# A change to a kernel

A Trainium2 kernel in raw Bass. Each change is traced through the code before it is run; then its result is given, and at the end why.

## The inputs

From the reference program:

~~~python
kernel_name = 'mk_macaron_d1_jaxref_r8_037da5'
~~~

The reference program's inputs, by name, type and shape:

~~~text
L0_attn_hidden_states: float32 [16, 256, 128]
L0_attn_W_qkv: float32 [128, 512]
L0_attn_W_g: float32 [128, 256]
L0_attn_W_proj: float32 [256, 128]
L0_attn_decay: float32 [8]
L0_ffn_Wq: float32 [128, 128]
L0_ffn_bq: float32 [128]
L0_ffn_Wk: float32 [128, 128]
L0_ffn_bk: float32 [128]
L0_ffn_Wv: float32 [128, 128]
L0_ffn_bv: float32 [128]
L0_ffn_Wo: float32 [128, 128]
L0_ffn_bo: float32 [128]
L0_ffn_router_w: float32 [128, 1]
L0_ffn_router_b: float32 [1]
L0_ffn_W1: float32 [4, 128, 512]
L0_ffn_b1: float32 [4, 512]
L0_ffn_W2: float32 [4, 512, 128]
L0_ffn_b2: float32 [4, 128]
L0_ffn_ln1_g: float32 [128]
L0_ffn_ln1_b: float32 [128]
L0_ffn_ln2_g: float32 [128]
L0_ffn_ln2_b: float32 [128]
~~~

## The kernel

This version passes the check below. Parts that the changes do not touch are left out, as marked.

~~~python
import numpy as np
import concourse.bass as bass
from concourse import mybir
from contextlib import ExitStack
FP32 = mybir.dt.float32
FP32R = mybir.dt.float32r
INT32 = mybir.dt.int32
BF16 = mybir.dt.bfloat16
ALU = mybir.AluOpType
ACT = mybir.ActivationFunctionType
AX = mybir.AxisListType
P = 128
BATCH, SEQ, DM = 16, 256, 128
TT = SEQ // P
LN_EPS = 1e-5
NH, HD = 16, 8
GROUPS, GH = 4, 4
NE, DFF = 4, 512
CHUNKS = NE * DFF // P
CPE = DFF // P
SCALE = HD ** -0.5
RH, RK, RV, RGROUPS = 8, 16, 32, 4
QK_DIM, V_DIM, SCALE_BASE, GN_EPS = 128, 256, 512.0, 1e-5
MAGIC = 0x5F3759DF
TILE = 256
TILES = BATCH + NE - 1
SEEN = 11
# ... lines 28 to 34 stand in the diff
RING = 8
ROW = 2 * DM + 1
XT_RING = 9
VC = 32
PAIR = GH * VC + VC // 2
def ffn_selectors():
    sel = np.zeros((P, GROUPS, 4, P), np.float32)
    for g in range(GROUPS):
        for j in range(GH):
            for d in range(HD):
                p = (g * GH + j) * HD + d
                for kind, parts in enumerate(((0, 1), (2,), (0, 2), (1,))):
                    for part in parts:
                        sel[p, g, kind, 32 * j + HD * part + d] = 1.0
# ... lines 49 to 60 left out
def rotary_tables():
    f = np.float32
    half = QK_DIM // 2
# ... lines 64 to 66 left out
    inv_freq = f(1.0) / f(10000.0) ** (np.arange(half, dtype=f) / f(half))
    angle = pos[:, None] * inv_freq[None, :]
    sin, cos = np.sin(angle), np.cos(angle)
    sign = np.tile(np.array([-1.0, 1.0], f), half)[:, None]
# ... lines 71 to 74 left out
def constants():
# ... lines 76 to 84 left out
    tile_rows = np.tile(np.arange(TILES, dtype=np.float32) * TILE, (P, 1))
# ... lines 86 to 92 left out
def packed(A):
    A = dict(A)
    columns = A.pop("W_qkv").T
    A["W_qkv"] = np.concatenate([spread_heads(columns[0:QK_DIM]), spread_heads(columns[QK_DIM:2 * QK_DIM]), columns[2 * QK_DIM:]], 0).T
    A["Wo"] = pair_heads(A["Wo"])
    A["w_att"] = np.concatenate([A.pop(n) for n in ("Wq", "Wk", "Wv", "Wo")], 1)
    A["bias_rows"] = np.concatenate([A.pop("b1").reshape(CHUNKS, P), A.pop("bq")[None], A.pop("bk")[None], pair_heads(A["bv"])[None]], 0)
    A["vecs"] = np.concatenate([A.pop(n).reshape(-1) for n in ("bv", "bo", "ln1_g", "ln1_b", "ln2_g", "ln2_b", "router_w", "router_b")])
    return A
def wait(eng, sem, value):
    if isinstance(value, int) and value <= 0:
        return
    eng.wait_ge(sem, value)
def build(nc, A):
    ctx = ExitStack()
    with ctx:
        def sb(name, shape, dt=FP32):
            return ctx.enter_context(nc.sbuf_tensor(name, shape, dt))
        def sem(name):
            return ctx.enter_context(nc.semaphore(name))
        xs = sb("xs", [P, BATCH, TT, DM])
        rows = sb("rows", [P, BATCH, TT, ROW])
        x1_all, resid, row_token = rows[:, :, :, 0:DM], rows[:, :, :, DM:2 * DM], rows[:, :, :, 2 * DM:ROW]
        stage = rows[:].rearrange("p b t c -> p (b t c)")[:, 0:2048]
# ... lines 117 to 119 left out
        n_tok = n_row + TILES + NE
# ... lines 121 to 124 left out
        tile_rows, round_up = small[0:1, n_row:n_row + TILES], small[0:1, n_row + TILES:n_row + TILES + NE]
# ... lines 126 to 128 left out
        sel_att = small[:, P + 1:n_att]
        eidx = small[:, n_att:n_tri].rearrange("p (t e) -> p t e", t=TT)
        ident_r = sb("ident_r", [P, P], FP32R)
# ... lines 132 to 142 stand in the diff
        bv_b, bo_b, g1_b, b1_b, g2_b, b2_b, rw_b = (vecs[:, n * P:(n + 1) * P] for n in range(7))
        rb_b = vecs[:, 7 * P:7 * P + 1]
        eps_col = sb("eps_col", [P, 1])
# ... lines 146 to 149 left out
        s_nat = sb("s_nat", [P, TT, DM])
        sT = sb("sT", [P, SEQ])
        qk = sb("qk", [P, 2, SEQ])
# ... lines 153 to 167 left out
        token_bufs = sb("token_bufs", [P, 9, TT, DM])
        y1, n1, xt1, rprod = (token_bufs[:, n] for n in range(4))
        bv_rep = token_bufs[:, 8, 0, :]
        probs_flat = probs[:].rearrange("p r t q -> p (r t q)")
        xs_flat = xs[:].rearrange("p b t d -> p (b t d)")
# ... lines 173 to 179 stand in the diff
        pos_f = sb("pos_f", [P, TT, NE])
        pos_all = sb("pos_all", [P, BATCH, TT], INT32)
        tick = sb("tick", [1, 128])
        tl_i = sb("tl_i", [1, 2, NE], INT32)
        tl_f = sb("tl_f", [1, 2, NE])
        tl_g = sb("tl_g", [1, 3, TILES])
        tl_r = sb("tl_r", [1, 2, TILES])
        tile_at = sb("tile_at", [1, 2, TILES], INT32)
        te_i = sb("te_i", [1, 2, NE], INT32)
        te_f = sb("te_f", [1, 2, NE])
        te_g = sb("te_g", [1, 3, EARLY])
        te_r = sb("te_r", [1, 2, EARLY])
# ... lines 192 to 194 left out
        later_rows = sb("later_rows", [1, TILES])
# ... lines 196 to 214 left out
        wproj = sb("wproj", [P, 2, DM])
# ... lines 216 to 239 left out
        xt = [m.rearrange("p (t c) -> p t c", t=TT) for m in
# ... lines 241 to 248 left out
        x_mid = nc.dram_tensor("x_mid", (BATCH * SEQ, DM), FP32, kind="Internal").ap()
        w_pack = nc.dram_tensor("w_pack", (NE, P, PACK), FP32, kind="Internal").ap()
        decay_rows = nc.dram_tensor("decay_rows", (RH, P, 513), FP32, kind="Internal").ap()
        duo = [ctx.enter_context(nc.psum_tensor(f"duo{n}", [P, 1024], FP32)) for n in range(4)]
        bank = [duo[n // 2][:, (n % 2) * 512:(n % 2) * 512 + 512] for n in range(8)]
        score_duo, prob_duo = duo[0], duo[1]
        score_bank, prob_bank = bank[0:2], bank[2:4]
        pv_bank, bank_a, bank_b, bank_c = bank[4], bank[5], bank[6], bank[7]
        ld_x, ld_xs, ld_xr, ld_b, ld_a, ld_c = sem("ld_x"), sem("ld_xs"), sem("ld_xr"), sem("ld_b"), sem("ld_a"), sem("ld_c")
        wr_ready, rhi_ready, rlo_ps = sem("wr_ready"), sem("rhi_ready"), sem("rlo_ps")
        ld_w, ld_e, ld_r, ld_d, sel_ready = sem("ld_w"), sem("ld_e"), sem("ld_r"), sem("ld_d"), sem("sel_ready")
        set_dve, set_pe, set_act, set_pool, set_prow, set_scr = sem("set_dve"), sem("set_pe"), sem("set_act"), sem("set_pool"), sem("set_prow"), sem("set_scr")
        prep_ln, ln1, ln2 = sem("prep_ln"), sem("ln1"), sem("ln2")
        seed = {"ln2": sem("seed_ln2")}
        neg_mean = {"prep": sem("neg_mean_prep"), "ln1": sem("neg_mean_ln1")}
        ln_sem = {"prep": prep_ln, "ln1": ln1, "ln2": ln2}
        sT_ps, sT_ready = sem("sT_ps"), sem("sT_ready")
        qk_ps, hi_ready, lo_ready = sem("qk_ps"), sem("hi_ready"), sem("lo_ready")
        v_ps, v_ready, va_ready, vb_ready = sem("v_ps"), sem("v_ready"), sem("va_ready"), sem("vb_ready")
        resid_ready, last_scaled = sem("resid_ready"), sem("last_scaled")
        ex_ps, ex_ready = sem("ex_ps"), sem("ex_ready")
        score_ps, max_done, m_ps, q2_ready = sem("score_ps"), sem("max_done"), sem("m_ps"), sem("q2_ready")
        prob_ps, exp_done, pv_done = sem("prob_ps"), sem("exp_done"), sem("pv_done")
        un_ready, att_ps, att_ready = sem("un_ready"), sem("att_ps"), sem("att_ready")
        attT_ps, attT_ready, wo_ps, y1_ready = sem("attT_ps"), sem("attT_ready"), sem("wo_ps"), sem("y1_ready")
        x1_ready, router, pos_ps, pos_ready, sorted_out = sem("x1_ready"), sem("router"), sem("pos_ps"), sem("pos_ready"), sem("sorted_out")
# ... lines 275 to 283 stand in the diff
        rqk_ps, rot_ready, rqk_ready, heads_ready = sem("rqk_ps"), sem("rot_ready"), sem("rqk_ready"), sem("heads_ready")
        rv_ps, rv_ready, z_ps, th_ready, gz_ready = sem("rv_ps"), sem("rv_ready"), sem("z_ps"), sem("th_ready"), sem("gz_ready")
        rs_ps, ret_ready, ro_ps = sem("rs_ps"), sem("ret_ready"), sem("ro_ps")
        oT_ready, on_ps, sq_ready, on_ready = sem("oT_ready"), sem("on_ps"), sem("sq_ready"), sem("on_ready")
        yr_ready, yT_ps, yT_ready, pr_ps, xr_done = sem("yr_ready"), sem("yT_ps"), sem("yT_ready"), sem("pr_ps"), sem("xr_done")
# ... lines 289 to 307 left out
        def slots(first, last):
            return range(first, last + 1)
        def at(b, base):
            return bass.ds(b - base, 1)
# ... lines 312 to 315 left out
        def is_last(b, base):
            return isinstance(b, int) and b == base + BATCH - 1
        def drained(i, base):
# ... lines 319 to 324 stand in the diff
            return pv_bank if k < EARLY else bank[4 + k % 2]
        def heads_bank(b):
            return bank[5] if final(b) else bank[6]
        def tokens_bank(b):
            return bank[4] if final(b) else bank[6]
        def output_bank(b):
            return (bank[7] if b == BATCH - 3 else bank[2]) if late(b) else bank[4]
        @block.sync
        def _(sp):
            xv = A["x"].rearrange("b (t p) d -> p b t d", p=P)
            sp.dma_start(xs[:, 0:2], xv[:, 0:2]).then_inc(ld_x, 16)
            sp.dma_start(bias_rows, A["bias_rows"]).then_inc(ld_b, 16)
            sp.dma_start(small[:], A["c_small"]).then_inc(ld_b, 16)
            sp.dma_start(w_att[:].rearrange("p n d -> p (n d)"), A["w_att"]).then_inc(ld_a, 16)
# ... lines 339 to 344 stand in the diff
            sp.dma_start(sinT[:].rearrange("p a t -> p (a t)"), A["c_sin"]).then_inc(ld_r, 16)
            sp.dma_start(wqkv[:], A["W_qkv"]).then_inc(ld_r, 16)
            sp.dma_start(wg[:], A["W_g"]).then_inc(ld_r, 16)
            sp.dma_start(wproj[:], A["W_proj"].rearrange("(a p) d -> p a d", p=P)).then_inc(ld_r, 16)
            sp.dma_start(dec[:, 0:1], A["decay"].rearrange("(h a) -> h a", a=1)).then_inc(ld_r, 16)
            sp.wait_ge(set_zero, 2)
            def clear_rows(n):
# ... lines 352 to 371 stand in the diff
            def experts(ph):
                first = ph * TILES
                def row_of(k):
# ... lines 375 to 377 left out
                def load_x(k):
                    n = first + k
                    wait(sp, yo_out[(n - XT_RING) % 3], 32 * ((n - XT_RING) // 3 + 1))
# ... lines 381 to 383 left out
                    if k == EARLY:
                        sp.wait_ge(sorted_out, (ph + 1) * 16 * (BATCH - SEEN) * TT)
                    sp.dma_start(xt[k % XT_RING], x_sorted[ph][bass.ds(row, TILE), :].rearrange("(t p) c -> p t c", p=P)).then_inc(xt_in[n % XT_RING], 16)
                def load_w(k):
                    n = first + k
                    wait(sp, up_ps, 4 * (n - 2))
# ... lines 390 to 397 stand in the diff
                    load_w(k)
                for k in range(3, EARLY):
                    load_x(k)
                    load_w(k)
                sp.wait_ge(tiles_ready, (ph + 1) * TILE_STEPS)
                load_x(EARLY)
                load_w(EARLY)
                load_x(EARLY + 1)
                for k in range(EARLY + 1, TILES):
                    if k + 1 < TILES:
                        load_x(k + 1)
                    load_w(k)
                for n in range(3):
                    sp.wait_ge(yo_out[n], 32 * ((first + TILES - 1 - n) // 3 + 1))
            experts(0)
            xm = x_mid.rearrange("(b t p) d -> p b t d", t=TT, p=P)
# ... lines 414 to 420 stand in the diff
            pe.wait_ge(ld_b, N_LDB)
            pe.transpose(bank_a[:, 0:CHUNKS + 3], bias_rows, ident[0:CHUNKS + 3, 0:CHUNKS + 3]).then_inc(set_pe, 1)
            turn = {}
# ... lines 424 to 427 left out
            idle_turns(2, bank[3])
# ... lines 429 to 449 left out
            def expand(b, g):
# ... lines 451 to 453 left out
                for n in range(2):
                    half = o[:, n * SEQ:(n + 1) * SEQ]
                    pe.matmul(half, sel_r[:, g, 2 * n, :], qk_hi[:, n, :], start=True, stop=False)
                    last = pe.matmul(half, sel_r[:, g, 2 * n + 1, :], qk_lo[:, n, :], start=False, stop=True)
# ... lines 458 to 466 left out
            def score_burst(b, h, b2, h2, first, second, turned=None):
                if first:
# ... lines 469 to 471 left out
                if second:
                    if h2 % GH == 0:
                        pe.wait_ge(q2_ready, b2 * 4 + h2 // GH + 1)
                    if turned == 1:
                        pe.wait_ge(max_done, (b2 + 1) * (NH // 2))
                    wait(pe, exp_done, b2 * (NH // 2) + h2 // 2 - (1 if turned else 0))
                banks = score_bank if turned is not None and turned % 2 else prob_bank
                for t in range(TT):
                    for n in range(2):
                        if first:
# ... lines 482 to 484 left out
                    for n in range(2):
                        if second:
                            last = shifted_part(b2, h2 + n, t, banks)
# ... lines 488 to 496 left out
            def weigh_values(b, g):
# ... lines 498 to 504 left out
                half, second = g // 2, g % 2
                into = pv_bank[:, half * SEQ:(half + 1) * SEQ]
                for t in range(TT):
                    for j in range(GH):
                        first = P * second + VC * j
                        last = pe.matmul(into[32 * j:32 * j + 32, :], v_st[:, half, t, first:first + VC], probs[:, (g * GH + j) % RING, t, :],
                                         start=(t == 0 and not second), stop=(t == TT - 1 and second == 1), skip_group_check=True)
                last.then_inc(pv_done, 1)
            def att_to_tokens(b):
                pe.wait_ge(un_ready, b * 2 + 2)
                o = take("b", att_ready, b + 1)
                for t in range(TT):
                    for half in range(2):
                        last = pe.transpose(o[:, (2 * t + half) * P:(2 * t + half + 1) * P], att_un[:, half, t * P:(t + 1) * P], ident[:])
# ... lines 519 to 531 left out
            def position(b, base):
# ... lines 533 to 538 left out
                for t in range(TT):
                    last = pe.matmul(o, ones_b[:], counts[:, t, :].unsqueeze(1).to_broadcast([P, TT, NE]), start=False, stop=True, skip_group_check=True)
# ... lines 541 to 549 left out
            def tiles(ph):
                first, base = ph * TILES, ph * BATCH
                def x_to_dims(k):
                    n = first + k
                    pe.wait_ge(xt_in[n % XT_RING], 16 * (n // XT_RING + 1))
                    if k == 0:
# ... lines 556 to 562 stand in the diff
                def up(k):
                    n = first + k
# ... lines 565 to 574 stand in the diff
                        pe.wait_ge(early_ready, ph * EARLY_STEPS + 13)
                        pe.wait_ge(un_ready, 2 * (base + BATCH))
                    if k == EARLY:
                        pe.wait_ge(tiles_ready, (ph + 1) * TILE_STEPS)
                    e = pe.value_load(tile_at[0:1, 1, k:k + 1], min_val=0, max_val=NE - 1)
                    pe.wait_ge(h_ready, 4 * n + 4)
                    wait(pe, z_ready, n if k <= EARLY else n - 1)
                    for t in range(TT):
                        for c in range(CPE):
                            last = pe.matmul(sum_bank(k)[:, t * P:(t + 1) * P], hid[:, n % 2, c, t * P:(t + 1) * P],
                                             w2[:, bass.ds(e * CPE + c, 1), :], start=(c == 0), stop=(c == CPE - 1))
                    last.then_inc(down_ps, 1)
                return x_to_dims, up, down
            def experts(ph, attend):
                base = ph * BATCH
                x_to_dims, up, down = tiles(ph)
                attend(base + 16, slots(0, 4))
                if ph == 0:
                    pe.wait_ge(ld_e, N_LDE)
# ... lines 594 to 615 left out
                for k in range(5, TILES + 1):
                    if k + 1 < TILES:
                        x_to_dims(k + 1)
                    if k < TILES:
                        up(k)
                    down(k - 1)
            def phase(base):
# ... lines 623 to 625 left out
                def body(i, part=range(PAIRS)):
# ... lines 627 to 632 left out
                    for p in part:
# ... lines 634 to 642 left out
                        if isinstance(i, int) and i == base and p in FIRST_IDLE[base // BATCH]:
                            idle_turns(FIRST_IDLE[base // BATCH][p], bank[3] if p < 5 else pv_bank)
# ... lines 645 to 690 left out
            def retention():
# ... lines 692 to 706 left out
                def tokens_times(o, m):
                    for t in range(TT):
                        half, cols = o[:, t * SEQ:(t + 1) * SEQ], slice(t * P, (t + 1) * P)
# ... lines 710 to 732 left out
                def gates(b):
                    wait(pe, xr_done, b - 3)
                    tokens_times(bank[4], 2).then_inc(z_ps, 1)
# ... lines 736 to 762 left out
                def values(b):
                    pe.wait_ge(rot_ready, b * 2 + 2)
                    tokens_times(bank[5], 3).then_inc(rv_ps, 1)
# ... lines 766 to 771 left out
                def take_rounded(b):
                    pe.wait_ge(rhi_ready, b + 1)
                    pe.matmul(bank[7][:, 0:SEQ], minus_r[:], rt_hi[:], start=False, stop=True, skip_group_check=True).then_inc(rlo_ps, 1)
# ... lines 775 to 832 left out
            pe.wait_ge(yo_ready, TILES)
# ... lines 834 to 856 left out
        def _(act):
            act.preload_act_table_set("natural_log_exp_and_others")
            act.wait_ge(set_pe, 1)
            act.activation(bias_cols[:], bank_a[:, 0:CHUNKS + 3], ACT.Copy).then_inc(set_act, 1)
# ... lines 861 to 867 left out
            def out_sT(b):
                act.wait_ge(sT_ps, b + 1)
                wait(act, v_ps, b)
                act.activation(sT[:], bank_b[:, 0:SEQ], ACT.Copy).then_inc(sT_ready, 1)
# ... lines 872 to 877 left out
            def out_v(b):
                act.wait_ge(v_ps, b + 1)
                wait(act, vb_ready, b)
                act.activation(v_nat[:].rearrange("p a t d -> p t a d"), bank_b[:, 0:SEQ].rearrange("p (t a d) -> p t a d", t=TT, a=2), ACT.Copy).then_inc(v_ready, 1)
# ... lines 882 to 886 left out
            def shift_q(b, g):
                act.wait_ge(m_ps, b * 4 + g + 1)
                wait(act, prob_ps, (b - 1) * (NH // 2) + 2 * g + 2)
                act.activation(q2_st[:, g, :], (bank_a, bank_a, bank_c, bank_a)[g][:, 0:SEQ], ACT.Copy).then_inc(q2_ready, 1)
            def exp(b, h, turned=None):
# ... lines 892 to 894 left out
                duo_now = score_duo if turned is not None and turned % 2 else prob_duo
                act.activation(probs[:, h % RING:h % RING + 2, :, :], duo_now[:].rearrange("p (n t q) -> p n t q", n=2, t=TT),
                               ACT.Exp, scale=SCALE).then_inc(exp_done, 1)
            def out_pv(b, half):
                act.wait_ge(pv_done, b * GROUPS + 2 * half + 2)
                if half == 0:
                    wait(act, att_ps, b)
                act.activation(att_un[:, half, :], pv_bank[:, half * SEQ:(half + 1) * SEQ], ACT.Copy).then_inc(un_ready, 1)
            def out_attT(b, base):
                act.wait_ge(attT_ps, b + 1)
                wait(act, wo_ps, b)
                act.activation(attT[:], (bank_b if is_last(b, base) else bank_c)[:, 0:SEQ], ACT.Copy).then_inc(attT_ready, 1)
            def tiles(ph):
                first = ph * TILES
                def copy_x(k):
# ... lines 910 to 916 stand in the diff
                    for c in range(CPE):
                        act.wait_ge(up_ps, 4 * n + c + 1)
                        act.activation(hid[:, n % 2, c, :], bank[c][:, 0:SEQ], ACT.Relu,
                                       bias=wside[:, n % 3, c:c + 1]).then_inc(h_ready, 1)
                def normal(k):
                    n = first + k
                    act.wait_ge(ln2, n * 8 + 8)
                    wait(act, yo_ready, n - 1)
                    for t in range(TT):
                        last = act.activation(zn[:, n % 2, t, :], z[:, n % 3, t, :], ACT.Identity, bias=drop[:, n % 2, t:t + 1], scale=unit[:, n % 2, t:t + 1])
                    last.then_inc(zn_ready, 1)
                return copy_x, relu, normal
            def experts(ph, attend):
                base, first = ph * BATCH, ph * TILES
                copy_x, relu, normal = tiles(ph)
# ... lines 932 to 939 left out
                seeds(first, "ln2")
# ... lines 941 to 943 left out
                seeds(first + 1, "ln2")
# ... lines 945 to 947 left out
                for k in range(4, TILES + 2):
                    if k + 1 < TILES:
                        copy_x(k + 1)
                    seeds(first + k - 2, "ln2")
                    if k < TILES:
                        relu(k)
                    normal(k - 2)
            def phase(base):
                def body(i, part=range(PAIRS)):
                    for p in part:
# ... lines 958 to 988 left out
            def retention():
                act.wait_ge(x_back[0], 16)
                def out_tokens(b):
# ... lines 992 to 995 left out
                    act.activation(nrm, tokens_bank(b)[:].rearrange("p (t v) -> p t v", t=TT), ACT.Copy).then_inc(on_ready, 1)
                def gate_tanh(b):
                    act.wait_ge(z_ps, b + 1)
                    wait(act, gz_ready, b)
                    act.activation(tanh_z, bank[4][:].rearrange("p (t v) -> p t v", t=TT), ACT.Tanh, scale=0.5).then_inc(th_ready, 1)
                def out_gated(b):
                    act.wait_ge(yT_ps, b + 1)
                    wait(act, pr_ps, b)
                    act.activation(yT, output_bank(b)[:].rearrange("p (a t) -> p a t", a=2), ACT.Copy).then_inc(yT_ready, 1)
                def part_heads(b):
                    act.wait_ge(rqk_ready, b + 1)
                    wait(act, rs_ps, b * 2)
                    act.activation(q_heads[:], qk[:, 0, :], ACT.Copy).then_inc(heads_ready, 1)
                    for n in range(2):
                        act.activation(k_heads[:, n, :], qk[:, 1, :], ACT.Copy, scale=parity[:, n:n + 1]).then_inc(heads_ready, 1)
                def out_heads(b):
                    act.wait_ge(ro_ps, b * 2 + 2)
                    wait(act, on_ps, b)
                    act.activation(outT, heads_bank(b)[:].rearrange("p (a t) -> p a t", a=2), ACT.Copy).then_inc(oT_ready, 1)
                def out_values(b):
                    act.wait_ge(rv_ps, b + 1)
                    wait(act, ro_ps, b * 2)
                    act.activation(v_ret, bank[5][:].rearrange("p (t v) -> p t v", t=TT), ACT.Copy).then_inc(rv_ready, 1)
                def out_dims(b):
# ... lines 1020 to 1022 left out
                    act.activation(rt_hi[:], bank[7][:, 0:SEQ], ACT.Copy).then_inc(rhi_ready, 1)
                def out_rest(b):
                    act.wait_ge(rlo_ps, b + 1)
                    act.activation(rt_lo[:], bank[7][:, 0:SEQ], ACT.Copy).then_inc(rT_ready, 1)
# ... lines 1027 to 1072 left out
        def _(dve):
# ... lines 1074 to 1077 left out
            dve.memset(took_to[:, NE:NE + 1], float(EARLY * TILE)).then_inc(set_dve, 1)
            dve.memset(bv_rep, 1.0).then_inc(set_bv, 1)
            dve.wait_ge(ld_x, 16)
            def later_setup(part):
# ... lines 1082 to 1090 left out
                elif part == 4:
# ... lines 1092 to 1094 left out
                    dve.tensor_tensor(wv_cen[:].rearrange("p (h v) -> p h v", h=RH), wv_heads,
                                      wv_mean[:].unsqueeze(2).to_broadcast([P, RH, RV]), ALU.add).then_inc(set_dve, 1)
# ... lines 1097 to 1118 left out
            def layer_norm_end(b, which, part, src=None, dst=None):
# ... lines 1120 to 1124 left out
                dve.wait_ge(done, b * 8 + 4 + part)
# ... lines 1126 to 1131 left out
            def split_qk(b):
                for n in range(2):
# ... lines 1134 to 1136 left out
                    dve.scalar_tensor_tensor(qk_lo[:, n, :], bank_b[:, n * SEQ:(n + 1) * SEQ], bias_cols[:, CHUNKS + n:CHUNKS + n + 1],
                                             qk_hi[:, n, :].bitcast(FP32), ALU.add, ALU.subtract).then_inc(lo_ready, 1)
            def maximum(b, h):
# ... lines 1140 to 1143 left out
                rows = mx[:, g % 2, :, :].rearrange("p t (j c) -> p j t c", c=32)[:, j:j + 2, :, 3 * HD]
# ... lines 1145 to 1147 left out
            def normalize(b):
# ... lines 1149 to 1153 left out
                dve.tensor_tensor(att.rearrange("p t (n d) -> p (t n) d", d=HD), m[:, :, 0:HD],
                                  rsum[:].unsqueeze(2).to_broadcast([P, TT * NH, HD]), ALU.mult).then_inc(att_ready, 1)
# ... lines 1156 to 1163 left out
            def last_scale(b):
                s = ln_scratch["ln1"]
                dve.wait_ge(ln1, b * 8 + 4)
                for t in range(TT):
                    dve.scalar_tensor_tensor(n1[:, t, :], y1[:, t, :], s["mv"][:, t, 0:1], g1_b, ALU.subtract, ALU.mult).then_inc(last_scaled, 1)
# ... lines 1169 to 1212 left out
            def early_table(ph, n):
# ... lines 1214 to 1229 left out
                elif n in (6, 7, 8):
                    e = n - 6
                    step = dve.tensor_scalar(te_g[:, e, :], tile_rows[:, 0:EARLY], last[:, e:e + 1], jump[:, e:e + 1], ALU.is_ge, ALU.mult)
                elif n == 9:
                    step = dve.tensor_tensor(te_r[:, 0, :], tile_rows[:, 0:EARLY], te_g[:, 0, :], ALU.add)
                elif n == 10:
                    step = dve.tensor_tensor(te_r[:, 1, :], te_r[:, 0, :], te_g[:, 1, :], ALU.add)
                elif n == 11:
                    step = dve.tensor_tensor(tile_at[:, 0, 0:EARLY], te_r[:, 1, :], te_g[:, 2, :], ALU.add)
                elif n == 12:
                    step = dve.tensor_scalar(tile_at[:, 1, 0:EARLY], tile_at[:, 0, 0:EARLY], 12, None, ALU.logical_shift_right)
                elif n == 13:
                    step = dve.tensor_scalar(took_to[:, 1:NE], last[:, 0:NE - 1], float(EARLY * TILE), None, ALU.min)
                elif n == 14:
                    step = dve.tensor_tensor(took[:], took_to[:, 1:NE + 1], took_to[:, 0:NE], ALU.subtract)
                elif n == 15:
                    step = dve.scalar_tensor_tensor(skip[:, 0:NE - 1], took[:, 1:NE], float(REGION), took[:, 0:NE - 1], ALU.add, ALU.subtract)
                else:
                    step = dve.tensor_scalar(later_rows[:, 0:TILES - EARLY], tile_rows[:, 0:TILES - EARLY], took_to[:, 1:2], None, ALU.add)
                step.then_inc(early_ready, 1)
            def tile_table(ph, part):
                up_to, n_tiles = tl_i[:, 0, :], tl_i[:, 1, :]
                jump, last = tl_f[:, 0, :], tl_f[:, 1, :]
                slot, left = tile_rows[:, 0:TILES - EARLY], slice(EARLY, TILES)
                for n in part:
# ... lines 1255 to 1262 left out
                    elif n == 2:
                        step = dve.scalar_tensor_tensor(last, n_tiles, float(TILE), took[:], ALU.mult, ALU.subtract)
# ... lines 1265 to 1271 left out
                    elif n == 9:
                        step = dve.tensor_tensor(tl_r[:, 0, left], later_rows[:, 0:TILES - EARLY], tl_g[:, 0, left], ALU.add)
# ... lines 1274 to 1278 left out
                        step = dve.tensor_scalar(tile_at[:, 1, left], tile_at[:, 0, left], 12, None, ALU.logical_shift_right)
                    elif n == 13:
                        step = dve.tensor_scalar(tile_at[:, 1, left], tile_at[:, 1, left], NE - 1, None, ALU.min)
# ... lines 1282 to 1294 stand in the diff
                    dve.wait_ge(xb_ready, n + 1)
                    dve.tensor_tensor(z[:, n % 3], sum_bank(k)[:, 0:SEQ].rearrange("p (t d) -> p t d", t=TT), xb[:, n % 3], ALU.add).then_inc(z_ready, 1)
                    dve.wait_ge(z_ready, n + 1)
                    layer_norm(n, "ln2", lambda t: z[:, n % 3, t, :], None)
                    dve.wait_ge(ln2, n * 8 + 2)
                    layer_norm_moments(n, "ln2")
                def moments(k):
                    n = first + k
                    for part in range(4):
                        layer_norm_end(n, "ln2", part)
                def finish(k):
                    n = first + k
                    dve.wait_ge(zn_ready, n + 1)
                    dve.tensor_tensor(zn[:, n % 2], zn[:, n % 2], g2_b.unsqueeze(1).to_broadcast([P, TT, P]), ALU.mult).then_inc(zg_ready, 1)
# ... lines 1309 to 1318 stand in the diff
                add_ffn(0)
                attend(base + 17, slots(3, 4))
                moments(0)
                attend(base + 17, slots(5, 5))
                add_ffn(1)
# ... lines 1324 to 1326 left out
                moments(1)
                add_ffn(2)
                attend(base + 18, slots(1, 3))
                attend(base + 18, slots(4, 7))
                finish(0)
                moments(2)
                add_ffn(3)
# ... lines 1334 to 1347 stand in the diff
                def body(i, part=range(PAIRS)):
                    def x_tile(t):
                        return xs[:, at(i + 2, base), t, :]
                    for p in part:
# ... lines 1352 to 1405 left out
            def retention():
# ... lines 1407 to 1409 left out
                for m, w in enumerate((wqkv[:, 0:256], wqk_sw[:], wg[:], wv_cen[:])):
                    dve.wait_ge(wr_ready, m + 1)
                    dve.tensor_tensor(wr_lo[:, m, :], w, wr_hi[:, m, :].bitcast(FP32), ALU.subtract).then_inc(wr_ready, 1)
# ... lines 1413 to 1420 left out
                def normalized(b, t):
# ... lines 1422 to 1424 left out
                    dve.tensor_scalar(s_nat[:, t, :], xs[:, at(b, 0), t, :], mv_r[:, t, 0:1],
                                      rs["rln"]["v"][:, t:t + 1], ALU.subtract, ALU.mult).then_inc(rln, 1)
# ... lines 1427 to 1448 left out
                def add_output(b):
                    dve.wait_ge(pr_ps, b + 1)
                    xb = xs[:, at(b, 0), :, :]
                    dve.tensor_tensor(xb, output_bank(b)[:, 0:SEQ].rearrange("p (a t d) -> p a t d", a=1, t=TT), xb, ALU.add).then_inc(xr_done, 1)
# ... lines 1453 to 1527 left out
        def _(pool):
# ... lines 1529 to 1537 left out
            def fills():
                pool.memset(v_st[:], 0.0).then_inc(set_pool, 1)
                pool.wait_ge(set_pool, 2)
                for half in range(2):
                    last = pool.memset(v_place(half, slice(HD, HD + 1)), 1.0)
# ... lines 1543 to 1545 left out
                pool.memset(blank.rearrange("p (n c) -> p n c", c=ROW)[:, :, 2 * DM:ROW], 1.0).then_inc(set_zero, 1)
# ... lines 1547 to 1550 left out
            def wide(v):
                return v.unsqueeze(1).to_broadcast([P, TT, P])
# ... lines 1553 to 1573 left out
            def place_v(b, half):
                if half == 0:
                    pool.wait_ge(v_ready, b + 1)
                wait(pool, pv_done, (b - 1) * GROUPS + 2 + 2 * half)
                src = v_nat[:, half, :, :].rearrange("p t (a j d) -> p (t a) j d", a=2, j=GH)
                pool.tensor_tensor(v_place(half, slice(0, HD)), src, ones_wide[:, 0:GH, :].unsqueeze(1).to_broadcast([P, 2 * TT, GH, HD]), ALU.mult).then_inc((va_ready, vb_ready)[half], 1)
# ... lines 1580 to 1584 left out
            def route_product(b, base):
                pool.wait_ge(x1_ready, b * 2 + 2)
                wait(pool, router, (b - 1) * 8 + 2)
                pool.tensor_tensor(rprod[:].unsqueeze(1), x1_all[:, at(b, base), :, :],
                                   rw_b.unsqueeze(1).unsqueeze(1).to_broadcast([P, 1, TT, P]), ALU.mult).then_inc(router, 1)
            beats = [0]
            def beat():
                beats[0] += 1
                return pool.tensor_tensor(tick[:, beats[0]:beats[0] + 1], ones_wide[0:1, 0, 0:1], ones_wide[0:1, 0, 0:1], ALU.mult)
# ... lines 1594 to 1596 left out
            def sort_out(b, base, bursts=None):
# ... lines 1598 to 1600 left out
                beat()
                if b == base:
                    pool.wait_ge(rows_zero[b // BATCH], 16)
                    beat()
                for t in range(TT):
                    if bursts is not None:
                        pool.wait_ge(prob_ps, bursts + t)
# ... lines 1608 to 1613 stand in the diff
                        place_v(i, 0)
                    if live(i, base) and live(i - 4, base):
                        sort_out(i - 4, base, (i - 1) * (NH // 2) + 6)
                    if live(i + 2, base):
# ... lines 1618 to 1627 left out
                    elif live(i - 2, base):
                        rstd(i - 2, "ln1")
                        wait(pool, x1_ready, (i - 2) * 2)
                        normalise(i - 2, "ln1", lambda t: y1[:, t, :], lambda t: n1[:, t, :], i - 1 - base // BATCH)
                        make_x1(i - 2, base)
                        route_product(i - 2, base)
# ... lines 1634 to 1639 stand in the diff
                        pool.wait_ge(tokens_set, 1)
                    if live(i - 3, base) and not live(i + 1, base):
                        sort_out(i - 3, base)
# ... lines 1643 to 1658 stand in the diff
                                                yo[:, n % 3, t, :], None, bounds_check=BATCH * SEQ - 1, oob_is_err=False).then_inc(yo_out[n % 3], 16)
                return add_b2, deliver
            def experts(ph, attend):
                base = ph * BATCH
                add_b2, deliver = tiles(ph)
                add_b2(0)
                attend(base + 16)
                add_b2(1)
                add_b2(2)
                attend(base + 17)
                add_b2(3)
                attend(base + 18)
# ... lines 1671 to 1677 stand in the diff
                    done, start, src, eps = {"rln": (rln, b * 8 + 4, mv_r[:, :, 1], eps_ln[:]),
                                             "gn": (gn, b * 5 + 1, ssq[:], eps_gn[:])}[which]
                    pool.wait_ge(done, start)
# ... lines 1681 to 1683 left out
                def gated(b):
# ... lines 1685 to 1687 left out
                    pool.tensor_tensor(y_ret, nrm, rows[:, at(b, 0), :, 0:SEQ], ALU.mult).then_inc(yr_ready, 1)
                def add_rotated(b):
                    pool.wait_ge(rot_ready, b * 2 + 2)
                    wait(pool, heads_ready, b * 3)
                    pool.tensor_tensor(qk[:], rot_a, rot_b, ALU.add).then_inc(rqk_ready, 1)
# ... lines 1693 to 1720 left out
INPUTS = {
# ... lines 1722 to 1724 left out
    "L0_ffn_router_b": "router_b", "L0_ffn_W1": "W1", "L0_ffn_b1": "b1", "L0_ffn_W2": "W2", "L0_ffn_b2": "b2",
    "L0_ffn_ln1_g": "ln1_g", "L0_ffn_ln1_b": "ln1_b", "L0_ffn_ln2_g": "ln2_g", "L0_ffn_ln2_b": "ln2_b",
}
def kernel(**inputs):
# ... lines 1729 to 1736 left out
    aps["out"] = nc.dram_tensor("out", (BATCH, SEQ, DM), FP32, kind="ExternalOutput").ap()
# ... lines 1738 to 1740 left out
~~~

## The check

Each version is built for the chip and then run in the instruction-level simulator with its race detector on. The run must end, and the outputs must be finite and agree with the reference within bounds. A version can fail by a data race, a semaphore race, a deadlock, NaN or inf, wrong values, a read of memory that it has not written, or a refusal by the build. The simulator fills memory that was never written with NaN and refuses most reads of bytes that still belong to an earlier tile. The race detector takes semaphore waits and drains, with what follows from them, as order. Queue order serves between TensorE's matmuls and transposes, except in the row-tile case below; on another engine it does not order a compute instruction's write after an earlier compute instruction's read, whatever the distance. It also counts as data races, when nothing orders them, two engines on one PSUM bank and 32-partition quadrant, reads included; two matmuls from different row tiles of one tiling mode into one bank and quadrant; and two Pool instructions in which different Q7 cores both read or both write the same 16 partitions, the cores being counted from each operand's start partition. A wait on an engine's compute instruction covers its earlier compute instructions. Most reads of SBUF or PSUM bytes last written under another tensor's name are refused, padding included.

## Change 1, to the kernel above

~~~diff
--- before.py
+++ after.py
@@ -28,7 +28,8 @@
 EARLY = SEEN - NE + 1
 REGION = BATCH * SEQ
 ROWS = NE * REGION + 8 * P
-PACK = CPE + DM
+PACK = 2 * DFF + CPE + DM
+WHOLE = EARLY
 TILE_STEPS = 14
 EARLY_STEPS = 17
 PAIRS = NH // 2
@@ -132,11 +133,12 @@
         sel_r = sb("sel_r", [P, GROUPS, 4, P], FP32R)
         w_att = sb("w_att_sb", [P, 4, P])
         wq, wk, wv, wo = (w_att[:, n, :] for n in range(4))
-        wbuf = sb("wbuf", [P, 3, DFF])
+        wbuf = sb("wbuf", [P, 3, 2 * DFF], FP32R)
         wside = sb("wside", [P, 3, CPE + DM])
         w2 = sb("w2", [P, CHUNKS, P])
         dm = sb("dm", [P, RH, 384])
         dm_flat = dm[:].rearrange("p h n -> p (h n)")
+        w1_stage = dm_flat[:, 0:2048]
         bias_rows = dm_flat[0:CHUNKS + 3, 2048:2176]
         bias_cols = sb("bias_cols", [P, CHUNKS + 3])
         vecs = sb("vecs_sb", [P, 7 * P + 1])
@@ -173,7 +175,8 @@
         hid = xs_flat[:, 0:2048].rearrange("p (n c q) -> p n c q", n=2, c=CPE)
         xb = xs_flat[:, 2816:3584].rearrange("p (n t d) -> p n t d", n=3, t=TT)
         zn, yo = token_bufs[:, 4:6], token_bufs[:, 6:9]
-        x_dims = sb("x_dims", [P, 2, SEQ])
+        x_hi = sb("x_hi", [P, 2, SEQ], FP32R)
+        x_lo = sb("x_lo", [P, 2, SEQ], FP32R)
         tri_b = sb("tri_b", [P, P], BF16)
         ones_b = sb("ones_b", [P, P], BF16)
         counts = sb("counts", [P, TT, NE], BF16)
@@ -275,9 +278,9 @@
         early_ready, sorted_early = sem("early_ready"), sem("sorted_early")
         cnt_ps, tiles_ready, x_back, row_ready, tokens_set = sem("cnt_ps"), sem("tiles_ready"), [sem(f"x_back{n}") for n in range(2)], sem("row_ready"), sem("tokens_set")
         set_zero, rows_zero = sem("set_zero"), [sem(f"rows_zero{n}") for n in range(2)]
-        pk_out = sem("pk_out")
+        pk_hi, pk_ready, pk_half, pk_out = sem("pk_hi"), sem("pk_ready"), sem("pk_half"), sem("pk_out")
         xt_in, wt_in, yo_out = [sem(f"xt_in{n}") for n in range(XT_RING)], [sem(f"wt_in{n}") for n in range(3)], [sem(f"yo_out{n}") for n in range(3)]
-        xT_ps, xd_ready, xb_ready = sem("xT_ps"), sem("xd_ready"), sem("xb_ready")
+        xT_ps, xd_ready, xlo_ready, xb_ready = sem("xT_ps"), sem("xd_ready"), sem("xlo_ready"), sem("xb_ready")
         up_ps, h_ready, down_ps, z_ready, zn_ready, zg_ready, yo_ready = sem("up_ps"), sem("h_ready"), sem("down_ps"), sem("z_ready"), sem("zn_ready"), sem("zg_ready"), sem("yo_ready")
         rln, gn, set_bv, rsum_ready = sem("rln"), sem("gn"), sem("set_bv"), sem("rsum_ready")
         rT_ps, rT_ready = sem("rT_ps"), sem("rT_ready")
@@ -319,6 +322,8 @@
             return isinstance(i, int) and i == base + BATCH
         def ahead(i, base):
             return isinstance(i, int) and i < base
+        def lo_count(ph, k):
+            return ph * (TILES - WHOLE) + k - WHOLE + 1
         def rows_bank(k):
             return bank_c if k < EARLY else bank[6 + k % 2]
         def sum_bank(k):
@@ -339,6 +344,7 @@
             sp.dma_start(stage[:, 0:2048], A["c_sel_ffn"]).then_inc(ld_c, 16)
             sp.dma_start(vecs[:], A["vecs"].partition_broadcast(P)).then_inc(ld_w, 16)
             sp.dma_start(xs[:, 2:4], xv[:, 2:4]).then_inc(ld_xs, 16)
+            sp.dma_start(w1_stage.rearrange("p (e n) -> p e n", e=NE), A["W1"].rearrange("e d n -> d e n")).then_inc(ld_e, 16)
             sp.dma_start(w2[:].rearrange("p (e c) n -> p e c n", e=NE), A["W2"].rearrange("e (c p) n -> p e c n", p=P)).then_inc(ld_e, 16)
             sp.dma_start(xs[:, 4:BATCH], xv[:, 4:BATCH]).then_inc(ld_xr, 16)
             sp.dma_start(cosT[:].rearrange("p a t -> p (a t)"), A["c_cos"]).then_inc(ld_r, 16)
@@ -352,20 +358,25 @@
                 sp.dma_start(x_sorted[n].rearrange("(p n) c -> p (n c)", p=P).rearrange("p (n w) -> p n w", w=8 * ROW),
                              blank.unsqueeze(1).to_broadcast([P, ROWS // (8 * P), 8 * ROW])).then_inc(rows_zero[n], 16)
             for e in range(NE):
-                sp.dma_start(w_pack[e, :, CPE:PACK], A["b2"][e].partition_broadcast(P)).then_inc(pk_out, 16)
+                sp.dma_start(w_pack[e, :, 2 * DFF + CPE:PACK], A["b2"][e].partition_broadcast(P)).then_inc(pk_out, 16)
             sp.wait_ge(set_act, 1)
-            sp.dma_start(w_pack[:, :, 0:CPE].rearrange("e p n -> p e n"),
+            sp.dma_start(w_pack[:, :, 2 * DFF:2 * DFF + CPE].rearrange("e p n -> p e n"),
                          bias_cols[:, 0:CHUNKS].rearrange("p (e n) -> p e n", e=NE)).then_inc(pk_out, 16)
             sp.wait_ge(ld_r, 6 * 16)
             clear_rows(0)
+            sp.wait_ge(pk_ready, 1)
+            sp.dma_start(w_pack[0:2, :, 0:2 * DFF].rearrange("e p n -> p e n"), wbuf[:, 0:2, :].bitcast(FP32)).then_inc(pk_half, 16)
             sp.wait_ge(set_pe, 1)
             sp.wait_ge(set_prow, 1)
             sp.dma_start(decay_rows[:, :, 0:384], prow[:].unsqueeze(1).to_broadcast([RH, P, 384])).then_inc(set_scr, 16)
             sp.wait_ge(set_scr, 16)
+            sp.wait_ge(pk_ready, 2)
+            sp.dma_start(w_pack[2:4, :, 0:2 * DFF].rearrange("e p n -> p e n"), wbuf[:, 0:2, :].bitcast(FP32)).then_inc(pk_half, 16)
             for n, width in ((0, 256), (256, 128)):
                 moved = bass.AP(tensor=decay_rows.tensor, offset=P, ap=[[512, P], [P * 513, RH], [1, width]])
                 sp.dma_start(dm[:, :, n:n + width], moved).then_inc(ld_d, 16)
             clear_rows(1)
+            sp.wait_ge(pk_half, 32)
             sp.wait_ge(pk_out, 16 * (NE + 1))
             for n in range(2):
                 sp.wait_ge(rows_zero[n], 16)
@@ -390,8 +401,11 @@
                     wait(sp, h_ready, 4 * (n - 2))
                     wait(sp, xb_ready, n - 2)
                     e = expert_of(k)
-                    sp.dma_start(wbuf[:, n % 3, :], A["W1"][bass.ds(e, 1), :, :].rearrange("e d n -> d (e n)")).then_inc(wt_in[n % 3], 16)
-                    sp.dma_start(wside[:, n % 3, :], w_pack[bass.ds(e, 1), :, :].rearrange("e p n -> p (e n)")).then_inc(wt_in[n % 3], 16)
+                    if k < WHOLE:
+                        sp.dma_start(rows[:, n % 3, :, 0:256], A["W1"][bass.ds(e, 1), :, :].rearrange("e d (t m) -> d (e t) m", t=TT)).then_inc(wt_in[n % 3], 16)
+                    else:
+                        sp.dma_start(wbuf[:, n % 3, :].bitcast(FP32), w_pack[bass.ds(e, 1), :, 0:2 * DFF].rearrange("e p n -> p (e n)")).then_inc(wt_in[n % 3], 16)
+                    sp.dma_start(wside[:, n % 3, :], w_pack[bass.ds(e, 1), :, 2 * DFF:PACK].rearrange("e p n -> p (e n)")).then_inc(wt_in[n % 3], 16)
                 sp.wait_ge(early_ready, ph * EARLY_STEPS + 13)
                 for k in range(3):
                     load_x(k)
@@ -414,7 +428,7 @@
             sp.dma_start(xs[:, 0:2], xm[:, 0:2]).then_inc(x_back[0], 16)
             sp.dma_start(xs[:, 2:BATCH], xm[:, 2:BATCH]).then_inc(x_back[1], 16)
             experts(1)
-        N_LDB, N_LDE = 2 * 16, 16
+        N_LDB, N_LDE = 2 * 16, 2 * 16
         SET_ATT, SET_DVE = 6, 29
         @block.tensor
         def _(pe):
@@ -556,7 +570,11 @@
                         pe.wait_ge(y1_ready, base + BATCH - 1)
                     if k == EARLY:
                         pe.wait_ge(y1_ready, base + BATCH)
-                    wait(pe, xd_ready, n if k < EARLY else n - 1)
+                    held = k - 1 if k < EARLY else k - 2
+                    if held < WHOLE:
+                        wait(pe, xd_ready, first + held + 1)
+                    else:
+                        pe.wait_ge(xlo_ready, lo_count(ph, held))
                     for t in range(TT):
                         last = pe.transpose(rows_bank(k)[:, t * P:(t + 1) * P], xt[k % XT_RING][:, t, 0:DM], ident[:])
                     last.then_inc(xT_ps, 1)
@@ -565,10 +583,20 @@
                     if k == 0:
                         pe.wait_ge(exp_done, (base + BATCH) * PAIRS)
                     pe.wait_ge(wt_in[n % 3], 32 * (n // 3 + 1))
-                    pe.wait_ge(xd_ready, n + 1)
+                    if k < WHOLE:
+                        pe.wait_ge(xd_ready, n + 1)
+                    else:
+                        pe.wait_ge(xlo_ready, lo_count(ph, k))
                     for c in range(CPE):
                         wait(pe, h_ready, 4 * (n - 1) + c + 1)
-                        pe.matmul(bank[c][:, 0:SEQ], wbuf[:, n % 3, c * P:(c + 1) * P], x_dims[:, n % 2, :], start=True, stop=True).then_inc(up_ps, 1)
+                        o = bank[c][:, 0:SEQ]
+                        hi, lo = (wbuf[:, n % 3, m * DFF + c * P:m * DFF + (c + 1) * P] for m in range(2))
+                        if k < WHOLE:
+                            pe.matmul(o, rows[:, n % 3, c // 2, c % 2 * P:c % 2 * P + P], qk[:, n % 2, :], start=True, stop=True).then_inc(up_ps, 1)
+                        else:
+                            pe.matmul(o, lo, x_hi[:, n % 2, :], start=True, stop=False)
+                            pe.matmul(o, hi, x_lo[:, n % 2, :], start=False, stop=False)
+                            pe.matmul(o, hi, x_hi[:, n % 2, :], start=False, stop=True).then_inc(up_ps, 1)
                 def down(k):
                     n = first + k
                     if k == 0:
@@ -910,7 +938,7 @@
                     n = first + k
                     act.wait_ge(xT_ps, n + 1)
                     wait(act, up_ps, 4 * (n - 1))
-                    act.activation(x_dims[:, n % 2, :], rows_bank(k)[:, 0:SEQ], ACT.Copy).then_inc(xd_ready, 1)
+                    act.activation((qk if k < WHOLE else x_hi)[:, n % 2, :], rows_bank(k)[:, 0:SEQ], ACT.Copy).then_inc(xd_ready, 1)
                 def relu(k):
                     n = first + k
                     wait(act, down_ps, n - 1)
@@ -1282,13 +1310,11 @@
                     step.then_inc(tiles_ready, 1)
             def tiles(ph):
                 first = ph * TILES
-                def late_b2(k):
+                def split_x(k):
                     n = first + k
-                    dve.wait_ge(xt_in[n % XT_RING], 16 * (n // XT_RING + 1))
-                    dve.wait_ge(wt_in[n % 3], 32 * (n // 3 + 1))
-                    dve.wait_ge(z_ready, n - 2)
-                    dve.tensor_tensor(xb[:, n % 3], xt[k % XT_RING][:, :, 0:DM],
-                                      wside[:, n % 3, CPE:].unsqueeze(1).to_broadcast([P, TT, DM]), ALU.add).then_inc(xb_ready, 1)
+                    dve.wait_ge(xd_ready, n + 1)
+                    dve.wait_ge(up_ps, 4 * (n - 1))
+                    dve.tensor_tensor(x_lo[:, n % 2, :], rows_bank(k)[:, 0:SEQ], x_hi[:, n % 2, :].bitcast(FP32), ALU.subtract).then_inc(xlo_ready, 1)
                 def add_ffn(k):
                     n = first + k
                     dve.wait_ge(down_ps, n + 1)
@@ -1309,10 +1335,10 @@
                     wait(dve, yo_out[n % 3], 32 * (n // 3))
                     dve.wait_ge(zg_ready, n + 1)
                     dve.tensor_tensor(yo[:, n % 3], zn[:, n % 2], xt[k % XT_RING][:, :, DM:2 * DM], ALU.add).then_inc(yo_ready, 1)
-                return late_b2, add_ffn, moments, finish
+                return split_x, add_ffn, moments, finish
             def experts(ph, attend):
                 base = ph * BATCH
-                late_b2, add_ffn, moments, finish = tiles(ph)
+                split_x, add_ffn, moments, finish = tiles(ph)
                 attend(base + 16, slots(0, 5))
                 attend(base + 16, slots(6, 7))
                 attend(base + 17, slots(0, 2))
@@ -1334,14 +1360,14 @@
                 tile_table(ph, range(TILE_STEPS))
                 finish(1)
                 for k in range(5, TILES + 2):
+                    if WHOLE <= k + 1 < TILES:
+                        split_x(k + 1)
                     moments(k - 2)
                     if k <= TILES:
                         add_ffn(k - 1)
                     if k == 5:
                         finish(2)
                     finish(k - 2)
-                    if k < TILES:
-                        late_b2(k)
             def phase(base):
                 if base:
                     dve.tensor_copy(counts[:], start_counts)
@@ -1608,6 +1634,20 @@
                         beat()
                     pool.indirect_dma_start(x_sorted[b // BATCH], bass.IndirectOffsetOnAxis(pos_all[:, b - base, t:t + 1], 0),
                                             rows[:, b - base, t, :], None).then_inc(sorted_early if b - base < SEEN else sorted_out, 16)
+            PACK_AT = {1: (0, 0, 0), 2: (0, 1, 0), 3: (0, 0, 1), 4: (0, 1, 1), 6: (1, 0, 0), 7: (1, 1, 0), 8: (1, 0, 1), 9: (1, 1, 1)}
+            def pack(half, n, part):
+                whole = w1_stage[:, (2 * half + n) * DFF:(2 * half + n + 1) * DFF]
+                if part == 0:
+                    if n == 0 and half == 0:
+                        pool.wait_ge(ld_e, N_LDE)
+                    if n == 0 and half == 1:
+                        pool.wait_ge(pk_half, 16)
+                    pool.tensor_copy(wbuf[:, n, 0:DFF], whole).then_inc(pk_hi, 1)
+                else:
+                    pool.wait_ge(pk_hi, 2 * half + 2)
+                    last = pool.tensor_tensor(wbuf[:, n, DFF:2 * DFF], whole, wbuf[:, n, 0:DFF].bitcast(FP32), ALU.subtract)
+                    if n == 1:
+                        last.then_inc(pk_ready, 1)
             def phase(base):
                 def body(i):
                     if live(i, base):
@@ -1634,6 +1674,8 @@
                         own_row(i - 2, base)
                     if live(i, base):
                         place_v(i, 1)
+                    if i in PACK_AT:
+                        pack(*PACK_AT[i])
                     if i == 3:
                         pool.wait_ge(sel_ready, 1)
                         pool.tensor_copy(row_token.bitcast(INT32), tokens.bitcast(INT32)).then_inc(tokens_set, 1)
@@ -1643,16 +1685,19 @@
                 return body
             def tiles(ph):
                 first = ph * TILES
-                def add_b2(k):
+                def add_b2(k, finished=None):
                     n = first + k
+                    if finished is not None:
+                        pool.wait_ge(yo_ready, first + finished + 1)
                     pool.wait_ge(xt_in[n % XT_RING], 16 * (n // XT_RING + 1))
                     pool.wait_ge(wt_in[n % 3], 32 * (n // 3 + 1))
                     wait(pool, z_ready, n - 2)
                     pool.tensor_tensor(xb[:, n % 3], xt[k % XT_RING][:, :, 0:DM], wide(wside[:, n % 3, CPE:]), ALU.add).then_inc(xb_ready, 1)
-                def deliver(k):
+                def deliver(k, awaited=False):
                     n = first + k
-                    pool.wait_ge(yo_ready, n + 1)
-                    beat()
+                    if not awaited:
+                        pool.wait_ge(yo_ready, n + 1)
+                        beat()
                     home = x_mid if ph == 0 else A["out"].rearrange("b s d -> (b s) d")
                     for t in range(TT):
                         pool.indirect_dma_start(home, bass.IndirectOffsetOnAxis(xt[k % XT_RING][:, t, 2 * DM:ROW].bitcast(INT32), 0),
@@ -1671,7 +1716,10 @@
                 add_b2(4)
                 deliver(0)
                 deliver(1)
-                for k in range(2, TILES):
+                for k in range(5, TILES):
+                    add_b2(k, k - 3)
+                    deliver(k - 3, True)
+                for k in range(TILES - 3, TILES):
                     deliver(k)
             def retention():
                 def rsqrt(which, b):
~~~

### Trace

1. The hunks, in order.
- PACK becomes 1024 + 4 + 128 = 1156, WHOLE = 8.
- `wbuf` becomes [P,3,1024] FP32R. `w1_stage` names `dm_flat[:,0:2048]`.
- `x_dims` becomes `x_hi`, `x_lo`, FP32R.
- Semaphores pk_hi, pk_ready, pk_half and xlo_ready appear, with `lo_count`.
- SP stages W1 on ld_e, moves the b2 and b1 columns of `w_pack`, writes hi/lo halves from `wbuf`, and branches `load_w` between `rows` and `wbuf`. N_LDE = 32.
- PE changes the bank wait in `x_to_dims` and uses one fp32 matmul or three FP32R matmuls in `up`.
- ACT copies to `qk` or `x_hi`.
- DVE drops `late_b2` and gains `split_x`.
- Pool gains `pack`, takes over every `add_b2`, and interleaves `deliver`.

2. Space: `wbuf` grows 6144 B and the x buffers 2048 B, so 8192 B per partition. Several allocations are in omitted lines, so the total cannot be formed; this remains a small open risk.

3. Can staging collide in `dm`? `w1_stage` is columns 0:2048 and bias_rows 2048:2176 of 3072. Pool waits ld_e 32 before its first read. The shifted decay DMAs into `dm` follow `sp.wait_ge(pk_ready, 2)`. That increment is on the last subtraction, n=1 of half 1, and covers the earlier Pool reads. No overlap remains.

4. Pool pack by hand. i=1 and 2 copy hi for experts 0 and 1 (pk_hi 1, 2). i=3 and 4 wait pk_hi 2 and subtract; the second raises pk_ready to 1. SP then sends `wbuf[:,0:2]` and raises pk_half to 16. At i=6 Pool waits pk_half 16 before overwriting slot 0. That closes both the DMA read and the earlier Pool subtraction reads. i=6,7 bring pk_hi to 4; i=8,9 wait for 4 and raise pk_ready to 2. The second pk_half increment depends on pk_ready 2, so it cannot satisfy the i=6 wait. In phase 1 the live body indices are near 16 and above, outside the keys 1 to 9. The copies and subtractions all start on partition 0, so each Q7 core keeps its own 16 partitions.

5. Can SP's new waits block Pool? `clear_rows(0)` is issued before the pk_ready wait, so `rows_zero[0]`, needed by sort_out(0) at i=4 ahead of pack, is already on its way. pk_half 16 needs only pk_ready 1. Decay and `clear_rows(1)` are later than before; beyond SP's own wait before experts, the needs for them are retention and phase 1. Readers of set_scr in omitted lines are unseen. Before experts SP waits pk_half 32, pk_out 80 (4 + 1 DMAs) and both rows_zero.

6. Do early W1 loads overwrite live `rows`? Slots 0, 1, 2, columns 0:256 hold x1 and resid of batches 0 to 2. Token column 256 is untouched. Batches 0 to 10 are scattered on `sorted_early`; later scatters read slots 11 to 15. `load_x(0)` reads sorted rows before `load_w(0)`; its exact early wait is in omitted lines 381 to 383, but the same completion is needed for its own read. Reuse is guarded by `up_ps, 4 * (n - 2)`: n=3 waits for 4, tile 0's four matmuls. For n=19, slot 1, retention and phase 1 have already consumed the old contents. W1 indexing: c=3 gives t=1, columns 128:256, original 384:512, as required. The writer and reader use the same tensor name.

7. Does `qk` conflict with attention? The printed `split_qk` reads bank_b and `qk_hi` and writes `qk_lo`; printed uses of `qk` belong to retention. Retention follows x_back, hence all of experts(0), and copy_x(0) of phase 1 follows retention's readers. Slot n%2 is released by up_ps 4(n-1).

8. PSUM bank waits. k=0: held=-1, so xd_ready >= first, as before. k=7 on bank_c waits first+7. k=8 on bank 6 waits first+7; k=9 on bank 7 waits first+8, the reader of tile 7. k=10 returns to bank 6 with held=8, xlo_ready >= ph*11+1, so the DVE read is finished. DVE itself waits xd_ready n+1, so ACT and DVE never read that bank together. k=18 waits lo_count(16) = ph*11+9. The count over k=8..18 is 11 per phase. The PSUM page of the Trainium skill asks for separation by bank and quadrant, reads included; these waits provide it.

9. Are x_lo and FP32R operands sound? `split_x` has one PSUM and one SBUF tensor input and writes SBUF. Its up_ps 4(n-1) wait frees the slot last read by tile n-2. PE waits xlo_ready, which implies x_hi. The three products start, continue and stop in one bank, and only the last increments up_ps, keeping four per tile. The omitted lo*lo term is tiny. Pool writes `wbuf` through its FP32R type; the DRAM trip preserves those bits. The printed expansion matmuls already use FP32R pairs.

10. Might DVE, ACT and PE form a cycle? At k=7 DVE starts with split_x(8). It needs copy_x(8), from ACT's round 7, and x_to_dims(8), from PE's round 7. PE's preceding down(5) needs add_ffn(4), round 5. At k=8 split_x(9) needs ACT's normal(5), supplied by moments(5) in DVE round 7. At k=9 split_x(10) needs x_to_dims(10), which needs xlo of tile 8, and PE's down(7), which needs add_ffn(6), round 7. At k=17 split_x(18) follows the same pattern; k=18 to 20 call none. The graph advances.

11. Does Pool's new order starve DVE? add_b2(5,2) waits finish(2), in DVE round 5; add_ffn(5) is in round 6. Generally finish(k-3) is in round k-1 and add_ffn(k) in round k+1. load_w(k) needs xb_ready of tile k-3, already issued. load_x(k+1) needs delivery k-8, earlier on Pool. The last merged trip is k=18 with deliver(15), then 16 to 18 follow.

12. Which waits went with `late_b2`? xt_in, wt_in and z_ready n-2 are all in Pool's `add_b2`. DVE's `finish` reads xt, but add_ffn waited xb_ready, which follows Pool's xt_in wait. The awaited deliver omits the beat, yet its yo_ready n+1 wait stands before the add and the DMA.

13. The riskiest new access is DVE's second read of the x bank, closed by `pe.wait_ge(xlo_ready, lo_count(ph, held))`; the W1 load into `rows` comes next, guarded by the sort completion and up_ps. Nothing printed yields a certain failure. Residual doubt concerns space and omitted aliases. The forecast is a pass.

Verdict before the run: it passes the check (chance of passing: 76 in 100).

### Result

The version passed the check.

## Why change 1 passed

A near version read memory that it had not written, or went out of bounds:

~~~text
RuntimeError: Attempt to read data for sbuf tensor x_hi (id: 39) accessed memory that's uninitialized
~~~

From that version to this one:

~~~diff
--- before.py
+++ after.py
@@ -1361,5 +1361,5 @@
                 finish(1)
                 for k in range(5, TILES + 2):
-                    if k + 1 < TILES:
+                    if WHOLE <= k + 1 < TILES:
                         split_x(k + 1)
                     moments(k - 2)
~~~

The tightest place is the pairing of writer and reader of `x_hi`. ACT fills `(qk if k < WHOLE else x_hi)[:, n % 2, :]`, and WHOLE equals EARLY, 11 - 4 + 1 = 8, so tiles 0 to 7 go to `qk` and only tiles 8 to 18 to `x_hi`. DVE's `split_x` always subtracts `x_hi[:, n % 2, :]`. Its wait `dve.wait_ge(xd_ready, n + 1)` cannot tell the two destinations apart, because both copies increment `xd_ready`. The guard `if WHOLE <= k + 1 < TILES:` makes round 7 the first caller, with `split_x(8)`.

With the near guard `if k + 1 < TILES:`, round 5 calls `split_x(6)`. In phase 0 that waits for xd_ready 7 and up_ps 20, both reachable, and then reads slot 0 of `x_hi`, while tile 6 sits in `qk`. The message names `x_hi` as uninitialized; it does not name the instruction, but that call is the likely one.

The guard also keeps `xlo_ready` at 11 increments per phase, as `lo_count` assumes through `TILES - WHOLE`. The near guard would give 13 per phase, for tiles 6 to 18; that effect is not run. The deciding rule, that the simulator refuses most reads of unwritten memory, comes from the check and the message.

On a chip. No chip run of this version is shown, and a pass in the simulator leaves that open.

The trace in hindsight. The forecast was right. Steps 8 and 10 carry the decision: they place the first split at tile 8, in DVE round 7, and count 11 `xlo_ready` increments for tiles 8 to 18, which recounts correctly. Neither says that `xd_ready` also rises for copies into `qk`, nor quotes the guard that keeps `split_x` off tiles 6 and 7. Step 13 ranks the bank reads as riskiest, while the near run failed on the unwritten `x_hi`. Steps 2, 5, 6 and 7 rest partly on left-out lines: the space total, the readers of `set_scr`, the early sort wait, and other uses of `qk`. The pass settles these doubts for the build and simulator only.

To carry over. When a change sends early tiles to one buffer and later tiles to another under one shared semaphore, check that every reader's loop guard, or its own branch, starts at the same tile as the writer's branch. Then count the reader's increments against the formula that waits on them.
